# A change to a kernel

A Trainium2 kernel in raw Bass. Each change is traced through the code before it is run; then its result is given, and at the end why.

## The inputs

From the reference program:

~~~python
kernel_name = 'mk_gps_d1_gnn_r8_09e7db'
~~~

The reference program's inputs, by name, type and shape:

~~~text
x: float32 [6250, 512]
src: int32 [100000]
dst: int32 [100000]
L0_gnn_W_src: float32 [512, 512]
L0_gnn_b_src: float32 [512]
L0_gnn_W_dst: float32 [512, 512]
L0_gnn_b_dst: float32 [512]
L0_gnn_W_val: float32 [512, 512]
L0_gnn_b_val: float32 [512]
L0_gnn_attn_l: float32 [8, 64]
L0_gnn_attn_r: float32 [8, 64]
L0_mix_Wq: float32 [512, 512]
L0_mix_Wk: float32 [512, 512]
L0_mix_Wv: float32 [512, 512]
L0_mix_Wo: float32 [512, 512]
L0_mix_omega_q: float32 [64, 64]
L0_mix_omega_k: float32 [64, 64]
L0_ffn_gate_w: float32 [1, 512, 8]
L0_ffn_experts: float32 [8, 512, 512]
~~~

## The kernel

This version passes the check below. Parts that the changes do not touch are left out, as marked.

~~~python
import concourse.bass as bass
from concourse import mybir
from contextlib import ExitStack
FP32 = mybir.dt.float32
INT32 = mybir.dt.int32
BF16 = mybir.dt.bfloat16
ALU = mybir.AluOpType
ACT = mybir.ActivationFunctionType
AX = mybir.AxisListType
N, D = 6250, 512
E = 100000
H, F = 8, 64
P = 125
T = N // P
ET = E // P
KC = D // 128
GT = 2 * P
G = N // GT
C = H // 2
NCH = 16
CL = E // NCH
CT = CL // P
X = 8
CAP = N // X
SLOT = 112
XT = 7
# ... lines 27 to 32 stand in the diff
MIDS = ET // TOPS
TB = 4
NB = -(-CT // TB)
EPS_LN = 1e-5
EPS_PHI = 1e-8
FCLAMP = 50.0
FAR = -1.0e30
BITS = 30
SINK = 8
SCALE = F ** -0.5
class Steps:
    def __init__(self, eng, sem, passed=None):
        self.passed = passed
        self.eng, self.sem, self.base, self.n, self.i, self.per = eng, sem, 0, 0, 0, 0
    def loop(self, i, per):
        if self.per == 0:
            self.base += self.n
        self.n, self.i, self.per = 0, i, per
    def end(self, trips):
        assert self.n == self.per, (self.n, self.per)
        self.base, self.n, self.i, self.per = self.base + trips * self.per, 0, 0, 0
    def done(self, ins, apart=False):
        self.n += 1
        ins.then_inc(self.sem, 1)
        self.eng.wait_ge(self.sem, self.i * self.per + self.base + self.n)
        if apart:
            self.eng.sem_inc(self.passed, 1)
def trips(eng, n, trip):
# ... lines 61 to 77 stand in the diff
              Wq, Wk, Wv, Wo, omega_q, omega_k, gate_w, experts, out):
    ctx = ExitStack()
    with ctx:
        def sb(name, shape, dt=FP32):
            return ctx.enter_context(nc.sbuf_tensor(name, shape, dt))
        def sem(name):
            return ctx.enter_context(nc.semaphore(name))
        def dram(name, shape):
            return nc.dram_tensor(name, shape, FP32, kind="Internal").ap()
        el_tab = dram("el_tab", (N, H))
        er_tab = dram("er_tab", (N, H))
        val_tab = dram("val_tab", (N, D))
        xm_tab = dram("xm_tab", (N, D))
        x1_tab = dram("x1_tab", (N, D))
# ... lines 92 to 94 left out
        xs_tab = dram("xs_tab", (ROWS, D))
        y_tab = dram("y_tab", (ROWS + 1, D))
# ... lines 97 to 103 left out
        acc = R1[0:P, 0:T * D].rearrange("p (t n) -> p t n", t=T)
        accd = R1[0:P, T * D:T * D + T * H].rearrange("p (t h) -> p t h", t=T)
# ... lines 106 to 109 left out
        ring = R2[0:P, 6400:6400 + RING * D].rearrange("p (s n) -> p s n", s=RING)
# ... lines 111 to 116 left out
        exp_w = R2[:, 0:X * KC * D].rearrange("p (e k n) -> p e k n", e=X, k=KC)
# ... lines 118 to 132 left out
        before = sb("before", [128, 128])
# ... lines 134 to 140 left out
        eps = sb("eps", [128, 1])
# ... lines 142 to 145 left out
        work = sb("work", [128, 6400])
        pring = work[0:P, 6072:6072 + 2 * HR * H].rearrange("p (a n) -> p a n", a=2)
        def wk(a, n):
            return work[:, a:a + n]
        x_in = [wk(1024 * b, 1024).rearrange("p (j n) -> p j n", j=2) for b in range(2)]
        xn = [wk(2048 + 1024 * b, 1024).rearrange("p (j n) -> p j n", j=2) for b in range(2)]
        elr_sb = [wk(a_, 32).rearrange("p (j n) -> p j n", j=2) for a_ in (4096, 6200)]
        st6 = wk(4128, 12).rearrange("p (j n) -> p j n", j=2)
        mv = wk(4140, 4).rearrange("p (j n) -> p j n", j=2)
        std = wk(4144, 2)
        rstd = wk(4146, 2)
        xT1 = [wk(4200 + 1000 * b, 1000) for b in range(2)]
        xT13 = [a_.rearrange("p (k n) -> p k n", k=KC) for a_ in xT1]
        xT = [wk(1000 * b, 1000).rearrange("p (k n) -> p k n", k=KC) for b in range(2)]
        ts = wk(2000, 1000)
        ts3 = ts.rearrange("p (k n) -> p k n", k=KC)
        ts2 = wk(3000, 1000)
        ts23 = ts2.rearrange("p (k n) -> p k n", k=KC)
        phi = wk(4000, 1024).rearrange("p (j n) -> p j n", j=2)
        vext = wk(5024, 1032).rearrange("p (j c n) -> p j c n", j=2, c=C)
        nk = wk(6056, 16).rearrange("p (j n) -> p j n", j=2)
        vout = R2[0:P, 14592:15616].rearrange("p (j n) -> p j n", j=2)
        rq = wk(2000, 1000)
        attnT = wk(3000, 1000)
        attnT3 = attnT.rearrange("p (k n) -> p k n", k=KC)
        xm = wk(0, 1024).rearrange("p (j n) -> p j n", j=2)
        cand = wk(0, 64).rearrange("p (k c) -> p k c", k=NCH)
        candv = wk(64, 32)
        ends = wk(96, 4)
        cfl = wk(100, 2)
        onehot = [wk(2112 + 128 * s, P) for s in range(2)]
        absd = [wk(2368 + 128 * s, P) for s in range(2)]
        iota_f = wk(2624, P)
        one125 = wk(2750, 1)
        zrow = wk(2752, D)
# ... lines 181 to 188 stand in the diff
        gK, gA, gB, sel, win, pre, cnt_t, keep = [work[0:P, a_:a_ + T * X]
                                                  for a_ in (5100, 2600, 2200, 3000, 3400, 4000, 4400, 5500)]
        slot_s = sb("slot_s", [P, T], INT32)
        slot_g = sb("slot_g", [P, T], INT32)
        rcnt = sb("rcnt", [P, T])
        noff = sb("noff", [P, T])
        tb = [sb(f"tb{i}", [P, T]) for i in range(3)]
        sm = sb("sm", [P, 8, X])
        smi = sb("smi", [P, 4, X], INT32)
        xs = [R1[0:SLOT, D * s:D * (s + 1)] for s in range(2)]
        xsT = [R1[:, 1024 + 448 * s:1472 + 448 * s] for s in range(2)]
        ys = [R1[0:SLOT, 2048 + D * s:2560 + D * s] for s in range(2)]
        yg = [R1[0:P, 3072 + D * s:3584 + D * s] for s in range(NF)]
        xf = [R1[0:P, 3072 + D * (NF + s):3584 + D * (NF + s)] for s in range(NF)]
        ps = ctx.enter_context(nc.psum_tensor("ps", [128, 8, 512], FP32))
        def two(b, rows=128):
            return ps[0:rows, b:b + 2, 0:500]
        def chunk(b, k, lo, n, rows=128):
            return ps[0:rows, b + k // 2, (k % 2) * GT + lo:(k % 2) * GT + lo + n]
# ... lines 208 to 222 stand in the diff
        xT_kept = [sem(f"xT_kept{b}") for b in range(2)]
        xT_loaded = [sem(f"xT_loaded{b}") for b in range(2)]
        val_written = [sem(f"val_written{j}") for j in range(2)]
        xm_in = [sem(f"xm_in{j}") for j in range(2)]
        xm_out = [sem(f"xm_out{j}") for j in range(2)]
        logits_in = [sem(f"logits_in{h_}") for h_ in range(2)]
        gathered = [sem(f"gathered{q}") for q in range(4)]
        xs_loaded = [sem(f"xs_loaded{s}") for s in range(2)]
# ... lines 231 to 234 left out
        def rows(tab, t):
            return tab[bass.ds(t * P, P), :]
        block = ctx.enter_context(nc.Block())
        @block.sync
        def _(sp_):
# ... lines 240 to 248 left out
            def load_x(g, b, used):
                if used is not None:
                    eng.wait_ge(S["xn_ready"], used)
                for j in range(2):
                    eng.dma_start(x_in[b][0:P, j, :], rows(x, 2 * g + j)).then_inc(x_loaded[b], 16)
            def keep_xT(g, b):
                eng.wait_ge(S["xnT_ready"], g + 1)
                eng.dma_start(xnT_all[:, :, bass.ds(g * GT, GT)], xT13[b]).then_inc(xT_kept[b], 16)
            el_v = el_tab.rearrange("(t p) h -> p t h", p=P)
            er_v = er_tab.rearrange("(t p) h -> p t h", p=P)
            def store_logits(g, b):
                eng.wait_ge(S["elr_ready"], g + 1)
                eng.dma_start(el_v[:, bass.ds(2 * g, 2), :], elr_sb[b][0:P, :, 0:H]).then_inc(elr_written[b], 16)
                eng.dma_start(er_v[:, bass.ds(2 * g, 2), :], elr_sb[b][0:P, :, H:2 * H]).then_inc(elr_written[b], 16)
            load_x(0, 0, None)
            def trip(i):
                load_x(2 * i + 1, 1, 4 * i)
                keep_xT(2 * i, 0)
                if not isinstance(i, int):
# ... lines 268 to 270 left out
                if not isinstance(i, int):
# ... lines 272 to 299 left out
            def load_xT(g, b, used):
                if used is not None:
                    eng.wait_ge(S["v_psum"], used)
                eng.dma_start(xT[b], xnT_all[:, :, bass.ds(g * GT, GT)]).then_inc(xT_loaded[b], 16)
            def store_val(g, b):
                for j in range(2):
                    eng.wait_ge(S["vg_read"], 2 * g + j + 1)
                    eng.dma_start(rows(val_tab, 2 * g + j), vout[:, j, :]).then_inc(val_written[j], 16)
# ... lines 308 to 321 left out
            def trip(g):
                for j in range(2):
                    eng.wait_ge(xm_out[j], 16 * g)
                    eng.dma_start(xm[0:P, j, :], rows(x, 2 * g + j)).then_inc(xm_in[j], 16)
                for j in range(2):
                    eng.wait_ge(S["xm_ready"], 2 * g + j + 1)
                    eng.dma_start(rows(xm_tab, 2 * g + j), xm[0:P, j, :]).then_inc(xm_out[j], 16)
# ... lines 329 to 336 left out
            eng.dma_start(ends_tab, ends).then_inc(S["ends_written"], 16)
            eng.wait_ge(S["ends_written"], 16)
            with nc.allow_non_contiguous_dma(reason="ends of chunks"):
                for c in range(NCH):
                    eng.dma_start(cand[H * c:H * c + H, :, :], ends_tab.rearrange("(k h) c -> h k c", h=H)).then_inc(S["ends_written"], 16)
            eng.wait_ge(S["segmax_ready"], 1)
            def hold(sem_, value):
                eng.wait_ge(sem_, value)
# ... lines 345 to 361 stand in the diff
            eng.wait_ge(S["block_summed"], T)
            for e_ in range(X):
                eng.dma_start(exp_w[:, e_, :, :], experts[e_].rearrange(wv4, p=128)).then_inc(S["experts_loaded"], 16)
            eng.wait_ge(S["scattered"], 16 * T)
            def load_xs(n, s, used):
                if used is not None:
                    eng.wait_ge(S["xs_transposed"], used)
                eng.dma_start(xs[s], xs_tab[bass.ds(n * SLOT, SLOT), :]).then_inc(xs_loaded[s], 16)
            def store_y(n, s):
                eng.wait_ge(S["y_ready"], n + 1)
                eng.dma_start(y_tab[bass.ds(n * SLOT, SLOT), :], ys[s]).then_inc(y_out[s], 16)
# ... lines 373 to 383 left out
            eng.wait_ge(S["x1_kept"], 16 * T)
            def trip(i):
                for s in range(NF):
                    eng.wait_ge(out_done[s], 16 * i)
                    eng.dma_start(xf[s], rows(x1_tab, NF * i + s)).then_inc(xf_loaded[s], 16)
                for s in range(NF):
                    eng.wait_ge(S["out_ready"], NF * i + s + 1)
                    eng.dma_start(rows(out, NF * i + s), xf[s]).then_inc(out_done[s], 16)
# ... lines 392 to 395 left out
        def _(eng):
            st = Steps(eng, S["pool_step"], S["pool_passed"])
# ... lines 398 to 404 left out
            st.done(eng.memset(eps[:, :], EPS_LN))
# ... lines 406 to 415 left out
            eng.dma_start(tops, dstT[0, :].partition_broadcast(P)).then_inc(S["tops_loaded"], 16)
            st.done(eng.memset(look, 0.0))
            eng.dma_start(er_starts.rearrange("(p r) h -> p (r h)", p=P), look).then_inc(S["tops_loaded"], 16)
# ... lines 419 to 421 left out
            eng.sem_inc(S["node_ready"], 1)
            for n, tab_ in enumerate((dstT[0:1, :].rearrange("o (a b) -> (o a) b", b=MIDS), dst.rearrange("(a b) -> a b", b=P))):
                w_ = tab_.shape[1]
                eng.wait_ge(S["row_ready"], n + 1)
                for t in range(T):
                    eng.indirect_dma_start(out=look[:, w_ * t:w_ * t + w_].bitcast(INT32), out_offset=None, in_=tab_,
                                           in_offset=bass.IndirectOffsetOnAxis(ap=slot_g[:, t:t + 1], axis=0)).then_inc(S["looked_up"], 16)
# ... lines 429 to 435 left out
            eng.indirect_dma_start(out=sm[0:NCH, 0, :], out_offset=None, in_=er_tab[:, :],
                                   in_offset=bass.IndirectOffsetOnAxis(ap=smi[0:NCH, 0, 0:1], axis=0)).then_inc(S["chunk_er"], 16)
# ... lines 438 to 441 left out
            eng.wait_ge(S["chunk_er"], 16)
# ... lines 443 to 474 left out
            eng.sem_inc(S["logits_kept"], 1)
# ... lines 476 to 483 left out
            eng.sem_inc(S["iota_ready"], 1)
            zb = zrow[0:P, :]
            eng.dma_start(xs_tab[N:ROWS, :], zb[0:ROWS - N, :]).then_inc(S["zero_written"], 16)
            eng.dma_start(y_tab[ROWS:ROWS + 1, :], zb[0:1, :]).then_inc(S["zero_written"], 16)
            for j in range(2):
                eng.wait_ge(val_written[j], 16 * G)
            eng.wait_ge(S["weights_kept"], NB)
            def quarter(i, q):
                eng.wait_ge(S["tile_free"], RING * i + 4 * q + 4)
# ... lines 493 to 497 left out
            def report(q, n):
                eng.wait_ge(gathered[q], 64 * n)
                eng.sem_inc(S["vals_ready"], 4)
            def trip(i):
                eng.dma_start(rows(xs_tab, i), zb).then_inc(S["zero_written"], 16)
# ... lines 503 to 514 left out
            eng.wait_ge(S["zero_written"], 16 * (T + 2))
            eng.wait_ge(S["slots_ready"], 1)
            eng.wait_ge(S["xn2_kept"], T)
            for t in range(T):
                eng.indirect_dma_start(out=xs_tab[:, :], out_offset=bass.IndirectOffsetOnAxis(ap=slot_s[:, t:t + 1], axis=0),
                                       in_=acc[:, t, :], in_offset=None,
                                       bounds_check=ROWS - 1, oob_is_err=False).then_inc(S["scattered"], 16)
# ... lines 522 to 524 left out
            for t in range(T):
                if t >= NF:
                    eng.wait_ge(S["out_ready"], t - NF + 1)
# ... lines 528 to 531 left out
        def _(pe):
            pe.sem_inc(S["tile_free"], RING)
            pe.sem_inc(S["onehot_free"], 2)
            pe.sem_inc(S["acc_free"], 2)
# ... lines 536 to 538 left out
            pe.wait_ge(S["welr_ready"], 1)
# ... lines 540 to 546 left out
            def turn(g, b, copied):
                if copied is not None:
                    pe.wait_ge(S["xnT_ready"], copied)
                for j in range(2):
# ... lines 551 to 553 left out
                    last.then_inc(S["xn_transposed"], 1)
# ... lines 555 to 571 left out
            pe.wait_ge(S["v_ones"], 1)
            def group(g, b, u):
                pe.wait_ge(xT_loaded[b], 16 * (u + 1))
                pe.wait_ge(S["fq_read"], g)
# ... lines 576 to 578 left out
                last.then_inc(S["kt_psum"], 1)
                pe.wait_ge(S["lq_read"], g)
                def values(j):
# ... lines 582 to 584 left out
                    last.then_inc(S["vg_psum"], 1)
                    pe.wait_ge(S["v_copied"], 2 * g + j)
# ... lines 587 to 589 left out
                def scores_k(j):
                    pe.wait_ge(S["fk_read"], 4 * g + 2 * j)
# ... lines 592 to 594 left out
                    last.then_inc(S["fk_psum"], 1)
                values(0)
                pe.wait_ge(S["kt_copied"], 2 * g + 2)
# ... lines 598 to 602 left out
                last.then_inc(S["qt_psum"], 1)
                values(1)
                pe.wait_ge(S["phi_ready"], 2 * g + 2)
                pe.wait_ge(S["v_copied"], 2 * g + 2)
                pe.wait_ge(S["kv_added"], g)
# ... lines 608 to 611 left out
                last.then_inc(S["kv_psum"], 1)
                pe.wait_ge(S["qt_copied"], 2 * g + 2)
                for c in range(C):
                    last = mm(chunk(0, c, 0, GT), omq[:, :], ts3[:, c, :])
                last.then_inc(S["fq_psum"], 1)
# ... lines 617 to 625 left out
            pe.wait_ge(S["kvb_ready"], 8)
            pe.wait_ge(S["phiq_ready"], G)
            pe.wait_ge(S["wo_loaded"], 16)
            def attention(g):
# ... lines 630 to 634 left out
                last.then_inc(S["qkv_psum"], 1)
# ... lines 636 to 649 left out
            pe.wait_ge(S["logits_kept"], 1)
            pe.wait_ge(S["ert_loaded"], 16)
            for first, tab_, b0, copied in ((0, ELP, 0, "el_t_copied"), (NB, ert, 2, "er_t_copied")):
                for k in range(NB):
# ... lines 654 to 658 left out
                    last.then_inc(S["seg_t_psum"], 1)
            pe.wait_ge(S["negdst_ready"], 1)
            pe.wait_ge(S["iota_ready"], 1)
            mm(ps[0:T, 4, 0:ET // 2], ones[0:1, 0:T], negdst[0:1, :].rearrange("p (u s) -> p u s", s=2)[:, :, 0]).then_inc(S["f_psum"], 1)
            pe.wait_ge(S["cmp_ready"], 1)
            mm(ps[0:1, 5, 0:T], cnt[0:T, 1:2], ident[0:T, 0:T]).then_inc(S["hi_psum"], 1)
            for k in range(NB):
                pe.wait_ge(S["weights_ready"], k + 1)
                if k >= 2:
                    pe.wait_ge(S["weights_kept"], k - 1)
                for g in range(TB * k, min(TB * k + TB, CT)):
                    last = pe.transpose(ps[0:P, 6 + k % 2, (g % TB) * 128:(g % TB) * 128 + 128], scan_x[:, g * P:g * P + P], ident[:, :])
                last.then_inc(S["weights_psum"], 1)
            pe.wait_ge(S["hi_ready"], 1)
            pe.wait_ge(S["weights_kept"], NB)
            zb16 = zrow.bitcast(BF16)
            def block_sums(c):
                lo = pe.value_load(hi_tab[0:1, bass.ds(c, 1)], min_val=0, max_val=ET // 2 - 1)
                hi = pe.value_load(hi_tab[0:1, bass.ds(c + 1, 1)], min_val=0, max_val=ET // 2 - 1)
                a = c % 2
                pe.wait_ge(S["acc_free"], c + 1)
                o512 = ps[0:P, bass.ds(2 * a, 1), :].rearrange("p a n -> p (a n)")
                o8 = ps[0:P, bass.ds(2 * a + 1, 1), 0:H].rearrange("p a n -> p (a n)")
                mm(o512, zb16[0:1, 0:P], zb16[0:1, 0:D], True, False)
                mm(o8, zb16[0:1, 0:P], zb16[0:1, 0:H], True, False)
                def tiles(u, lastone):
                    for s in range(2):
                        pe.wait_ge(S["msg_ready"], 2 * u + s + 1)
                        pe.wait_ge(S["onehot_ready"], 2 * (u + c) + s + 1)
                        stop = lastone and s == 1
                        m = mm(o512, onehot[s][0:P, :], ring[:, bass.ds((2 * u + s) % RING, 1), :].rearrange("p a n -> p (a n)"), False, stop)
                        if not lastone:
                            m.then_inc(S["tile_free"], 1)
                        mm(o8, onehot[s][0:P, :], EW[:, bass.ds(2 * u + s, 1), :].rearrange("p a n -> p (a n)"), False, stop)\
                            .then_inc(S["onehot_free"], 1)
                with pe.If(lo < hi):
                    with pe.Fori(lo, hi) as u:
                        tiles(u, False)
                tiles(hi, True)
            def gates(t):
                pe.wait_ge(S["xT6_ready"], t + 1)
                pe.wait_ge(S["gate_read"], t)
                for k in range(KC):
                    last = mm(ps[0:P, 6, 0:X], xT63[:, k, :], gw[:, k, :], k == 0, k == KC - 1)
                last.then_inc(S["gate_psum"], 1)
            def turn_xn2(t):
                pe.wait_ge(S["xn2_ready"], t + 1)
                pe.wait_ge(S["xT6_ready"], t)
# ... lines 707 to 720 stand in the diff
            trips(pe, SINK, trip)
            def trip(i):
                pe.wait_ge(S["cnt_ready"], i + 1)
                mm(ps[0:P, 1, 0:X], ones[0:P, 0:P], sm[:, 1, :]).then_inc(S["cnt_psum"], 1)
            trips(pe, BITS + 1, trip)
            for r in range(2):
                pe.wait_ge(S["pre_ready"], r + 1)
                mm(ps[0:P, 2, 0:T * X], before[0:P, 0:P], win)
                mm(ps[0:P, 3, 0:T * X], ones[0:P, 0:P], win).then_inc(S["pre_psum"], 1)
            pe.wait_ge(S["experts_loaded"], 16 * X)
            def routed(n, s, e_):
                pe.wait_ge(xs_loaded[s], 16 * (n // 2 + 1))
                pe.wait_ge(S["xsT_copied"], n)
                for k in range(KC):
                    last = pe.transpose(ps[:, 4 + s, k * SLOT:k * SLOT + SLOT], xs[s][:, 128 * k:128 * k + 128], ident[0:SLOT, 0:SLOT])
                last.then_inc(S["xs_transposed"], 1)
                pe.wait_ge(S["xsT_copied"], n + 1)
                pe.wait_ge(S["y_ready"], n)
                for k in range(KC):
                    last = mm(ps[0:SLOT, 6 + s, :], xsT[s][:, k * SLOT:k * SLOT + SLOT],
                              exp_w[:, bass.ds(e_, 1), k, :].rearrange("p a n -> p (a n)"), k == 0, k == KC - 1)
                last.then_inc(S["y_psum"], 1)
# ... lines 743 to 747 left out
        def _(act):
            st = Steps(act, S["act_step"])
            fn = act.activation
            act.wait_ge(S["consts_ready"], 2)
            def deviation(g):
                for j in range(2):
                    act.wait_ge(S["var_ready"], 2 * g + j + 1)
                    fn(std[0:P, j:j + 1], mv[0:P, j, 1:2], ACT.Sqrt, bias=eps[0:P, :]).then_inc(S["std_ready"], 1)
            def copy_xT(g, b, kept):
                act.wait_ge(S["xn_transposed"], 2 * g + 2)
# ... lines 758 to 760 left out
                fn(xT1[b], two(2 * b), ACT.Copy).then_inc(S["xnT_ready"], 1)
# ... lines 762 to 766 left out
            with act.Fori(1, G // 2) as i:
# ... lines 768 to 776 left out
            def group(g):
                act.wait_ge(S["kt_psum"], g + 1)
                act.wait_ge(S["phiq_ready"], g)
                fn(ts, two(0), ACT.Copy, scale=SCALE).then_inc(S["kt_copied"], 1)
                fn(ts2, two(0), ACT.Square, scale=SCALE).then_inc(S["kt_copied"], 1)
                def v_copy(j):
                    act.wait_ge(S["v_psum"], 2 * g + j + 1)
                    act.wait_ge(S["kv_psum"], g)
                    fn(vext[0:P, j, :, 0:128], ps[0:P, 3, :].rearrange("p (c n) -> p c n", c=C), ACT.Copy).then_inc(S["v_copied"], 1)
                v_copy(0)
                for j in range(2):
                    act.wait_ge(S["fk_read"], 4 * g + 2 * j + 2)
                    fn(phi[0:P, j, :], phi[0:P, j, :], ACT.Exp).then_inc(S["kexp_done"], 1)
                    fn(nk[0:P, j, :], nk[0:P, j, :], ACT.Exp, scale=-0.5).then_inc(S["kexp_done"], 1)
                act.wait_ge(S["qt_psum"], g + 1)
                act.wait_ge(S["fk_psum"], 2 * g + 2)
                fn(ts, two(0), ACT.Copy, scale=SCALE).then_inc(S["qt_copied"], 1)
                fn(ts2, two(0), ACT.Square, scale=SCALE).then_inc(S["qt_copied"], 1)
                v_copy(1)
                act.wait_ge(S["fq_read"], g + 1)
                fn(ts, ts, ACT.Exp).then_inc(S["qexp_done"], 1)
                act.wait_ge(S["lq_read"], g + 1)
                fn(ts2, ts2, ACT.Exp, scale=-0.5).then_inc(S["qexp_done"], 1)
# ... lines 800 to 802 left out
            for k in range(NB):
                act.wait_ge(S["seg_t_psum"], k + 1)
                n = min(TB, CT - TB * k) * P
                fn(scan_e[:, TB * k * P:TB * k * P + n], ps[:, k % 2, 0:n], ACT.Copy).then_inc(S["el_t_copied"], 1)
            act.wait_ge(S["dst_read"], 1)
            m3 = scan_m.rearrange("q (p g) -> q g p", g=CT)
            for k in range(NB):
                act.wait_ge(S["seg_t_psum"], NB + k + 1)
                n = min(TB, CT - TB * k)
                fn(m3[:, TB * k:TB * k + n, :], ps[:, 2 + k % 2, 0:n * P].rearrange("q (g p) -> q g p", g=n), ACT.Copy).then_inc(S["er_t_copied"], 1)
            for k in range(NB):
                act.wait_ge(S["shifted"], k + 1)
                x_ = scan_x[:, TB * k * P:min(TB * k * P + TB * P, CL)]
                fn(x_, x_, ACT.Exp).then_inc(S["weights_ready"], 1)
            act.wait_ge(S["iota_ready"], 1)
            act.wait_ge(S["hi_ready"], 1)
            def onehots(u, c):
                for s in range(2):
                    k2 = 2 * (u + c) + s
                    fn(absd[s][0:P, :], iota_f[0:P, :], ACT.Abs, bias=negdst[:, bass.ds(2 * u + s, 1)]).then_inc(S["act_step"], 1)
# ... lines 823 to 834 stand in the diff
                    onehots(hi, c + 1)
                return hi
            def copy_sums(c, hi):
                act.wait_ge(S["onehot_free"], 2 * (hi + c) + 2 + 2)
                a = c % 2
                fn(acc[:, bass.ds(c, 1), :].rearrange("p a n -> p (a n)"), ps[0:P, bass.ds(2 * a, 1), :].rearrange("p a n -> p (a n)"), ACT.Copy)\
                    .then_inc(S["block_summed"], 1)
                fn(accd[:, bass.ds(c, 1), :].rearrange("p a n -> p (a n)"), ps[0:P, bass.ds(2 * a + 1, 1), 0:H].rearrange("p a n -> p (a n)"), ACT.Copy)\
# ... lines 843 to 864 stand in the diff
                    act.wait_ge(S["xs_transposed"], n + 1)
                    act.wait_ge(S["y_psum"], n)
                    fn(xsT[s], ps[:, 4 + s, 0:KC * SLOT], ACT.Copy).then_inc(S["xsT_copied"], 1)
            trips(act, X * XT // 2, trip)
        @block.vector
        def _(v):
            st = Steps(v, S["dve_step"], S["dve_passed"])
            v.wait_ge(S["elr_params"], 96)
            for w_, a_, o_ in ((s_wsrc, s_al, 0), (s_wdst, s_ar, H)):
                st.done(v.tensor_tensor(out=s_prod, in0=w_, in1=a_.unsqueeze(1).to_broadcast([128, KC, D]), op=ALU.mult))
                st.done(v.tensor_reduce(out=welr[:, :, o_:o_ + H], in_=s_prod.rearrange("p k (h f) -> p k h f", h=H), axis=AX.X, op=ALU.add))
            for b_, a_, o_ in ((s_bs, s_al, 0), (s_bd, s_ar, H)):
                st.done(v.tensor_tensor(out=b_, in0=b_, in1=a_, op=ALU.mult))
                st.done(v.tensor_reduce(out=belr[:, o_:o_ + H], in_=b_[0:P, :].rearrange("p (h f) -> p h f", h=H), axis=AX.X, op=ALU.add))
            v.sem_inc(S["welr_ready"], 1)
            def norm(g, b, u):
                v.wait_ge(x_loaded[b], 32 * (u + 1))
                for j in range(2):
                    st.done(v.bn_stats(out=st6[0:P, j, :], in_=x_in[b][0:P, j, :]), apart=True)
                    v.bn_aggr(out=mv[0:P, j, :], in_=st6[0:P, j, :]).then_inc(S["var_ready"], 1)
                for j in range(2):
                    v.wait_ge(S["std_ready"], 2 * g + j + 1)
                    st.done(v.reciprocal(rstd[0:P, j:j + 1], std[0:P, j:j + 1]))
                    v.tensor_scalar(xn[b][0:P, j, :], x_in[b][0:P, j, :], mv[0:P, j, 0:1], rstd[0:P, j:j + 1], ALU.subtract, ALU.mult)\
# ... lines 889 to 894 left out
            def trip(i):
                st.loop(i, 8)
                for b in range(2):
                    v.wait_ge(S["xn_transposed"], 4 * i)
                    norm(2 * i + b, b, i)
                    if not isinstance(i, int) or i > 0:
# ... lines 901 to 908 left out
            def first_top():
                v.wait_ge(S["node_ready"], 1)
                v.wait_ge(S["tops_loaded"], 32)
# ... lines 912 to 916 left out
            def first_tile():
                v.wait_ge(S["looked_up"], 16 * T)
# ... lines 919 to 923 left out
            def first_edge():
                v.wait_ge(S["looked_up"], 32 * T)
# ... lines 926 to 952 left out
            v.wait_ge(S["xn_transposed"], 2 * G - 2)
# ... lines 954 to 961 left out
            v.memset(vext[:, :, :, 128:129], 1.0).then_inc(S["v_ones"], 1)
            v.wait_ge(S["val_params"], 32)
            v.wait_ge(S["consts_ready"], 2)
            def trip(g):
                st.loop(g, 3)
                def values(j):
                    v.wait_ge(S["vg_psum"], 2 * g + j + 1)
# ... lines 969 to 971 left out
                for j in range(2):
                    v.wait_ge(S["fk_psum"], 2 * g + j + 1)
                    v.wait_ge(S["kv_psum"], g)
                    v.tensor_scalar(phi[0:P, j, :], ps[0:P, 4, :], FCLAMP, None, ALU.min).then_inc(S["fk_read"], 1)
                    v.tensor_scalar(nk[0:P, j, :], ps[0:P, 7, 0:H], EPS_PHI * EPS_PHI, None, ALU.max).then_inc(S["fk_read"], 1)
                for j in range(2):
                    v.wait_ge(S["kexp_done"], 4 * g + 2 * j + 2)
                    st.done(v.tensor_scalar(nk[0:P, j, :], nk[0:P, j, :], EPS_PHI, None, ALU.max))
                    p3 = phi[0:P, j, :].rearrange("p (h m) -> p h m", h=H)
                    v.tensor_tensor(out=p3, in0=p3, in1=nk[0:P, j, :].unsqueeze(2).to_broadcast([P, H, F]), op=ALU.mult)\
                        .then_inc(S["phi_ready"], 1)
                values(1)
                v.wait_ge(S["kv_psum"], g + 1)
                v.wait_ge(S["kv_added"], g)
                v.tensor_tensor(out=kvacc[:, :, :], in0=kvacc[:, :, :], in1=ps[:, 5:7, 0:258], op=ALU.add).then_inc(S["kv_added"], 1)
                v.wait_ge(S["fq_psum"], g + 1)
                v.tensor_scalar(ts, two(0), FCLAMP, None, ALU.min).then_inc(S["fq_read"], 1)
                v.wait_ge(S["lq_psum"], g + 1)
                v.tensor_scalar(ts2, two(2), EPS_PHI * EPS_PHI, None, ALU.max).then_inc(S["lq_read"], 1)
                v.wait_ge(S["qexp_done"], 2 * g + 2)
                st.done(v.tensor_scalar(ts2, ts2, EPS_PHI, None, ALU.max))
                v.tensor_tensor(out=xnT_all[:, :, bass.ds(g * GT, GT)], in0=ts3, in1=ts23, op=ALU.mult).then_inc(S["phiq_ready"], 1)
            trips(v, G, trip)
            st.end(G)
            v.wait_ge(S["kv_added"], G)
            kv4 = kvacc[:, :, :].rearrange("p b (q n) -> p (b q) n", n=129)
            for r in range(2):
                h_ = slice(F * r, F * r + F)
                for c in range(C):
                    v.tensor_copy(kob[h_, c, h_], kv4[h_, c, 128:129].to_broadcast([F, F])).then_inc(S["dve_misc"], 1)
                v.tensor_copy(kvb[h_, :, h_], kv4[h_, :, h_]).then_inc(S["kvb_ready"], 4)
            v.wait_ge(S["dve_misc"], 2 * C)
            def divide(g):
                v.wait_ge(S["qkv_psum"], g + 1)
# ... lines 1006 to 1024 left out
            v.sem_inc(S["negdst_ready"], 1)
            v.wait_ge(S["dst_loaded"], 16 * NCH)
            st.done(v.tensor_copy(scan_d, scan_m.bitcast(INT32)))
            v.sem_inc(S["dst_read"], 1)
            st.done(v.tensor_tensor(out=scan_p[:, 1:CL], in0=scan_d[:, 1:CL], in1=scan_d[:, 0:CL - 1], op=ALU.is_equal))
            st.done(v.memset(scan_p[:, 0:1], 0.0))
            v.wait_ge(S["er_t_copied"], NB)
            st.done(v.tensor_tensor_scan(out=scan_x, data0=scan_p[:, 0:CL], data1=scan_m, initial=0.0, op0=ALU.mult, op1=ALU.add))
            v.wait_ge(S["el_t_copied"], NB)
            st.done(v.tensor_tensor(out=scan_x, in0=scan_x, in1=scan_e, op=ALU.add))
            st.done(v.scalar_tensor_tensor(out=scan_x, in0=scan_x, scalar=0.2, in1=scan_x, op0=ALU.mult, op1=ALU.max))
            st.done(v.tensor_scalar(scan_p[:, 0:CL], scan_p[:, 0:CL], -1.0, -FAR, ALU.add, ALU.mult))
# ... lines 1037 to 1042 left out
            v.wait_ge(S["f_psum"], 1)
            v.wait_ge(S["iota_ready"], 1)
# ... lines 1045 to 1047 left out
            v.sem_inc(S["cmp_ready"], 1)
            v.wait_ge(S["hi_psum"], 1)
            st.done(v.memset(hi_tab[0:1, 0:1], 0))
            st.done(v.tensor_copy(hi_tab[0:1, 1:T + 1], ps[0:1, 5, 0:T]))
            v.sem_inc(S["hi_ready"], 1)
            v.wait_ge(S["ends_written"], 16 * (NCH + 1))
            cd = cand.rearrange("p k (a b) -> p (k a) b", b=2)
            for side, edge in ((0, scan_d[:, 0:1]), (1, scan_d[:, CL - 1:CL])):
                st.done(v.tensor_scalar(candv, cd[:, :, 0], edge, FAR, ALU.not_equal, ALU.mult))
                st.done(v.tensor_tensor(out=candv, in0=candv, in1=cd[:, :, 1], op=ALU.add))
                st.done(v.tensor_reduce(out=cfl[:, side:side + 1], in_=candv, axis=AX.X, op=ALU.max))
                st.done(v.tensor_scalar(scan_m, scan_d, edge, FAR, ALU.not_equal, ALU.mult))
                st.done(v.scalar_tensor_tensor(out=scan_e, in0=scan_m, scalar=cfl[:, side:side + 1], in1=scan_e, op0=ALU.add, op1=ALU.max))
            v.sem_inc(S["segmax_ready"], 1)
            for k in range(NB):
                lo_, hi_ = TB * k * P, min(TB * k * P + TB * P, CL)
                v.tensor_tensor(out=scan_x[:, lo_:hi_], in0=scan_x[:, lo_:hi_], in1=scan_e[:, lo_:hi_], op=ALU.subtract)\
                    .then_inc(S["shifted"], 1)
            ew_v = EW.rearrange("p (c g) h -> p g c h", c=NCH)
            for k in range(NB):
                v.wait_ge(S["weights_psum"], k + 1)
                n = min(TB, CT - TB * k)
                v.tensor_copy(ew_v[:, TB * k:TB * k + n, :, :], ps[0:P, 6 + k % 2, 0:n * 128].rearrange("p (g c h) -> p g c h", g=n, c=NCH))\
                    .then_inc(S["weights_kept"], 1)
            v.wait_ge(S["weights_kept"], NB)
            def messages(u):
                for s in range(2):
                    v.wait_ge(S["vals_ready"], 2 * u + s + 1)
                    r3 = ring[:, bass.ds((2 * u + s) % RING, 1), :].rearrange("p a (h f) -> p (a h) f", h=H)
                    w_ = EW[:, bass.ds(2 * u + s, 1), :].rearrange("p a h -> p (a h)").unsqueeze(2).to_broadcast([P, H, F])
                    v.tensor_tensor(out=r3, in0=r3, in1=w_, op=ALU.mult).then_inc(S["msg_ready"], 1)
            def block_messages(c):
                lo = v.value_load(hi_tab[0:1, bass.ds(c, 1)], min_val=0, max_val=ET // 2 - 1)
                hi = v.value_load(hi_tab[0:1, bass.ds(c + 1, 1)], min_val=0, max_val=ET // 2 - 1)
                with v.If(lo < hi):
                    with v.Fori(lo, hi) as u:
                        messages(u + 1)
            def read_gates(t):
# ... lines 1086 to 1099 stand in the diff
                st.done(v.tensor_scalar(den[0:P, :], accd[:, bass.ds(t, 1), :].rearrange("p a n -> p (a n)"), 1e-16, None, ALU.max))
                st.done(v.reciprocal(den[0:P, :], den[0:P, :]))
                v.wait_ge(S["block_summed"], t + 1)
                a3 = a1.rearrange("p (h f) -> p h f", h=H)
                st.done(v.tensor_tensor(out=a3, in0=a3, in1=den[0:P, :].unsqueeze(2).to_broadcast([P, H, F]), op=ALU.mult))
                v.wait_ge(S["xm_back"], 16 * (t + 1))
                v.tensor_tensor(out=slot_of(t), in0=slot_of(t), in1=a1, op=ALU.add).then_inc(S["x1_ready"], 1)
# ... lines 1107 to 1126 stand in the diff
                return a_.rearrange("p (t e) -> p e t", e=X)
            def over_t(a_):
                return a_.unsqueeze(1).to_broadcast([P, T, X])
            def over_e(a_):
                return a_.unsqueeze(2).to_broadcast([P, T, X])
            sa, sr, lose = tb[0], tb[1], tb[2]
            v.wait_ge(S["gate_read"], T)
            st.done(v.memset(sa[:, :], 1.0))
            def trip(i):
                st.loop(i, 6)
                st.done(v.tensor_tensor(out=te(gB), in0=te(gK), in1=over_e(sa[:, :]), op=ALU.mult))
                st.done(v.tensor_reduce(out=sm[:, 0, :], in_=et(gB), axis=AX.X, op=ALU.add))
                v.sem_inc(S["col_ready"], 1)
                v.wait_ge(S["col_psum"], i + 1)
                st.done(v.reciprocal(sm[:, 2, :], ps[0:P, 0, 0:X]))
                st.done(v.tensor_tensor(out=te(gB), in0=te(gK), in1=over_t(sm[:, 2, :]), op=ALU.mult))
                st.done(v.tensor_reduce(out=sr[:, :], in_=te(gB), axis=AX.X, op=ALU.add))
                st.done(v.reciprocal(sa[:, :], sr[:, :]))
            trips(v, SINK, trip)
            st.end(SINK)
            st.done(v.tensor_tensor(out=te(gA), in0=te(gB), in1=over_e(sa[:, :]), op=ALU.mult))
# ... lines 1148 to 1150 left out
            def trip(i):
                st.loop(i, 6)
# ... lines 1153 to 1155 left out
                v.sem_inc(S["cnt_ready"], 1)
                v.wait_ge(S["cnt_psum"], i + 1)
                st.done(v.scalar_tensor_tensor(out=hit, in0=ps[0:P, 1, 0:X], scalar=float(CAP), in1=bit, op0=ALU.is_ge, op1=ALU.mult))
                st.done(v.tensor_tensor(out=cur, in0=cur, in1=hit, op=ALU.bitwise_or))
                st.done(v.tensor_scalar(bit, bit, 0.5, None, ALU.mult))
# ... lines 1161 to 1166 left out
            v.sem_inc(S["cnt_ready"], 1)
            v.wait_ge(S["cnt_psum"], BITS + 1)
            st.done(v.tensor_scalar(sm[:, 3, :], ps[0:P, 1, 0:X], -1.0, float(CAP), ALU.mult, ALU.add))
# ... lines 1170 to 1172 left out
            def rank(r):
                v.sem_inc(S["pre_ready"], 1)
                v.wait_ge(S["pre_psum"], r + 1)
# ... lines 1176 to 1200 left out
            v.sem_inc(S["slots_ready"], 1)
            def trip(i):
                for s in range(2):
                    n = 2 * i + s
                    v.wait_ge(S["y_psum"], n + 1)
                    v.wait_ge(y_out[s], 16 * i)
                    v.tensor_copy(ys[s], ps[0:SLOT, 6 + s, :]).then_inc(S["y_ready"], 1)
            trips(v, X * XT // 2, trip)
            def trip(i):
                for s in range(NF):
                    v.wait_ge(yg_loaded[s], 16 * (i + 1))
                    v.wait_ge(xf_loaded[s], 16 * (i + 1))
                    v.scalar_tensor_tensor(out=xf[s], in0=yg[s], scalar=rcnt[:, bass.ds(NF * i + s, 1)], in1=xf[s], op0=ALU.mult, op1=ALU.add)\
                        .then_inc(S["out_ready"], 1)
# ... lines 1215 to 1236 left out
~~~

## The check

Each version is built for the chip and then run in the instruction-level simulator with its race detector on. The run must end, and the outputs must be finite and agree with the reference within bounds. A version can fail by a data race, a semaphore race, a deadlock, NaN or inf, wrong values, a read of memory that it has not written, or a refusal by the build. The simulator fills memory that was never written with NaN and refuses most reads of bytes that still belong to an earlier tile.

## Change 1, to the kernel above

~~~diff
--- before.py
+++ after.py
@@ -27,6 +27,7 @@
 XR = SLOT * XT
 ROWS = X * XR
 RING = 16
+LAG = 5
 NF = 5
 HR = 10
 TOPS = 25
@@ -61,17 +62,24 @@
     trip(0)
     with eng.Fori(1, n) as i:
         trip(i)
-def staggered(eng, step, steps=None):
-    for c in range(3):
-        step(c, True)
+def staggered(eng, stages, steps=None, per=0):
+    def step(c):
+        for n, f in stages:
+            if n <= c < T + n:
+                f(c - n)
+    for c in range(LAG):
+        step(c)
     if steps:
-        steps.n -= 15
-    with eng.Fori(3, T) as c:
-        step(c, True)
+        steps.n -= per * LAG
+    with eng.Fori(LAG, T) as c:
+        if steps:
+            steps.loop(c, per)
+        for n, f in stages:
+            f(c - n)
     if steps:
         steps.end(T)
-    for c in range(T, T + 3):
-        step(c, False)
+    for c in range(T, T + LAG):
+        step(c)
 def rev(a):
     return a[:, ::-1]
 def gps_layer(nc, x, srcT, dstT, dst, W_src, b_src, W_dst, b_dst, W_val, b_val, attn_l, attn_r,
@@ -181,8 +189,10 @@
         thr = wk(3266, 1)
         cmp = wk(3272, ET // 2)
         cnt = wk(3674, 2)
-        xmb = wk(0, 1024).rearrange("p (j n) -> p j n", j=2)
-        xn2b = wk(1024, D)
+        xmb = wk(0, 4 * D).rearrange("p (j n) -> p j n", j=4)
+        xn2b = wk(5500, D)
+        mvs = wk(6020, 4).rearrange("p (j n) -> p j n", j=2)
+        stds = wk(6024, 2)
         den = wk(4150, H)
         xT6 = wk(4200, 500)
         xT63 = xT6.rearrange("p (k n) -> p k n", k=KC)
@@ -208,15 +218,15 @@
         names = """elr_params omega_params xn_ready xnT_ready elr_ready idx_loaded val_params proj_params consts_ready
             row_ready er_back elr_psum v_psum vg_read lq_psum wo_loaded er_started ert_loaded xm_ready wo_psum
             attn_ready dst_loaded ends_ready ends_written segmax_ready sp_passed xm_back x1_ready x1_kept
-            xn2_ready block_summed experts_loaded scattered xs_transposed y_ready out_ready pool_step
-            pool_passed tops_loaded node_ready looked_up starts_moved chunk_er logits_kept iota_ready
-            zero_written weights_kept tile_free vals_ready slots_ready xn2_kept onehot_free acc_free welr_ready
-            xn_transposed v_ones fq_read kt_psum lq_read vg_psum v_copied fk_read fk_psum kt_copied qt_psum
-            phi_ready kv_added kv_psum qt_copied fq_psum kvb_ready phiq_ready qkv_psum seg_t_psum negdst_ready
-            f_psum cmp_ready hi_psum weights_ready weights_psum hi_ready msg_ready onehot_ready xT6_ready
-            gate_read gate_psum xn2_transposed col_ready col_psum cnt_ready cnt_psum pre_ready pre_psum
-            xsT_copied y_psum act_step var_ready std_ready kexp_done qexp_done el_t_copied dst_read er_t_copied
-            shifted dve_step dve_passed dve_misc""".split()
+            xn2_kept block_summed experts_loaded scattered xs_transposed y_ready out_ready pool_step pool_passed
+            tops_loaded node_ready looked_up starts_moved chunk_er logits_kept iota_ready zero_written
+            weights_kept tile_free vals_ready slots_ready onehot_free acc_free welr_ready xn_transposed v_ones
+            fq_read kt_psum lq_read vg_psum v_copied fk_read fk_psum kt_copied qt_psum phi_ready kv_added
+            kv_psum qt_copied fq_psum kvb_ready phiq_ready qkv_psum seg_t_psum negdst_ready f_psum cmp_ready
+            hi_psum weights_ready weights_psum hi_ready msg_ready onehot_ready xT6_ready gate_read gate_psum
+            xn2_ready xn2_transposed col_ready col_psum cnt_ready cnt_psum pre_ready pre_psum xsT_copied y_psum
+            act_step var_ready std_ready kexp_done qexp_done el_t_copied dst_read er_t_copied shifted dve_step
+            dve_passed dve_misc""".split()
         S = {n: sem(n) for n in names}
         x_loaded = [sem(f"x_loaded{b}") for b in range(2)]
         elr_written = [sem(f"elr_written{b}") for b in range(2)]
@@ -345,17 +355,18 @@
                 eng.sem_inc(S["sp_passed"], 1)
             def load_xm(t):
                 hold(S["xm_back"], 16 * t)
-                eng.dma_start(xmb[0:P, bass.ds(t % 2, 1), :].rearrange("p a n -> p (a n)"), rows(xm_tab, t)).then_inc(S["xm_back"], 16)
+                eng.dma_start(xmb[0:P, bass.ds(t % 4, 1), :].rearrange("p a n -> p (a n)"), rows(xm_tab, t)).then_inc(S["xm_back"], 16)
             def store_x1(t):
                 hold(S["x1_ready"], t + 1)
                 hold(S["x1_kept"], 16 * t)
-                eng.dma_start(rows(x1_tab, t), xmb[0:P, bass.ds(t % 2, 1), :].rearrange("p a n -> p (a n)")).then_inc(S["x1_kept"], 16)
-            load_xm(0)
-            load_xm(1)
-            store_x1(0)
-            with eng.Fori(2, T) as t:
-                hold(S["x1_kept"], 16 * (t - 1))
-                hold(S["xn2_ready"], t - 1)
+                eng.dma_start(rows(x1_tab, t), xmb[0:P, bass.ds(t % 4, 1), :].rearrange("p a n -> p (a n)")).then_inc(S["x1_kept"], 16)
+            for t in range(4):
+                load_xm(t)
+            for t in range(3):
+                store_x1(t)
+            with eng.Fori(4, T) as t:
+                hold(S["x1_kept"], 16 * (t - 3))
+                hold(S["xn2_kept"], t - 3)
                 load_xm(t)
                 store_x1(t - 1)
             store_x1(T - 1)
@@ -707,14 +718,7 @@
                 for k in range(KC):
                     last = pe.transpose(ps[:, 4, k * P:k * P + P], xn2b[0:P, 128 * k:128 * k + 128], ident[0:P, 0:P])
                 last.then_inc(S["xn2_transposed"], 1)
-            def step(c, sums):
-                if sums:
-                    block_sums(c)
-                if not isinstance(c, int) or c >= 3:
-                    gates(c - 3)
-                if not isinstance(c, int) or 2 <= c < T + 2:
-                    turn_xn2(c - 2)
-            staggered(pe, step)
+            staggered(pe, ((0, block_sums), (4, gates), (3, turn_xn2)))
             def trip(i):
                 pe.wait_ge(S["col_ready"], i + 1)
                 mm(ps[0:P, 0, 0:X], ones[0:P, 0:P], sm[:, 0, :]).then_inc(S["col_psum"], 1)
@@ -823,12 +827,18 @@
                     act.wait_ge(S["act_step"], k2 + c + 1)
                     act.wait_ge(S["onehot_free"], k2 + 1)
                     fn(onehot[s][0:P, :], absd[s][0:P, :], ACT.Relu, scale=-1.0, bias=1.0).then_inc(S["onehot_ready"], 1)
+            def copy_xn2(t):
+                act.wait_ge(S["xn2_transposed"], t + 1)
+                act.wait_ge(S["gate_psum"], t)
+                fn(xT6, ps[:, 4, 0:500], ACT.Copy).then_inc(S["xT6_ready"], 1)
             def block_onehots(c):
                 lo = act.value_load(hi_tab[0:1, bass.ds(c, 1)], min_val=0, max_val=ET // 2 - 1)
                 hi = act.value_load(hi_tab[0:1, bass.ds(c + 1, 1)], min_val=0, max_val=ET // 2 - 1)
                 with act.If(lo < hi):
                     with act.Fori(lo, hi) as u:
                         onehots(u + 1, c)
+                if not isinstance(c, int) or c >= 4:
+                    copy_xn2(c - 4)
                 fn(iota_f[0:P, :], iota_f[0:P, :], ACT.Identity, bias=one125[0:P, :]).then_inc(S["act_step"], 1)
                 act.wait_ge(S["act_step"], 2 * (hi + c) + 2 + c + 1)
                 if not isinstance(c, int) or c < T - 1:
@@ -843,22 +853,13 @@
                     .then_inc(S["acc_free"], 1)
             def deviation2(t):
                 act.wait_ge(S["var_ready"], T + t + 1)
-                fn(std[0:P, 0:1], mv[0:P, 0, 1:2], ACT.Sqrt, bias=eps[0:P, :]).then_inc(S["std_ready"], 1)
-            def copy_xn2(t):
-                act.wait_ge(S["xn2_transposed"], t + 1)
-                act.wait_ge(S["gate_psum"], t)
-                fn(xT6, ps[:, 4, 0:500], ACT.Copy).then_inc(S["xT6_ready"], 1)
-                fn(acc[:, bass.ds(t, 1), :].rearrange("p a n -> p (a n)"), xn2b[0:P, :], ACT.Copy).then_inc(S["xn2_kept"], 1)
-            def step(c, sums):
-                if sums:
-                    hi = block_onehots(c)
-                    copy_sums(c, hi)
-                if not isinstance(c, int) or 1 <= c < T + 1:
-                    deviation2(c - 1)
-                if not isinstance(c, int) or 2 <= c < T + 2:
-                    copy_xn2(c - 2)
+                fn(stds[0:P, bass.ds(t % 2, 1)], mvs[0:P, bass.ds(t % 2, 1), 1:2].rearrange("p a n -> p (a n)"), ACT.Sqrt, bias=eps[0:P, :])\
+                    .then_inc(S["std_ready"], 1)
             onehots(0, 0)
-            staggered(act, step)
+            def last_xn2(c):
+                if isinstance(c, int) and c >= T - 4:
+                    copy_xn2(c)
+            staggered(act, ((0, lambda c: copy_sums(c, block_onehots(c))), (2, deviation2), (4, last_xn2)))
             def trip(i):
                 for s in range(2):
                     n = 2 * i + s
@@ -1086,14 +1087,15 @@
                 v.wait_ge(S["gate_psum"], t + 1)
                 v.tensor_scalar(gK[:, bass.ds(t * X, X)], ps[0:P, 6, 0:X], 1e-10, None, ALU.max).then_inc(S["gate_read"], 1)
             def slot_of(t):
-                return xmb[0:P, bass.ds(t % 2, 1), :].rearrange("p a n -> p (a n)")
+                return xmb[0:P, bass.ds(t % 4, 1), :].rearrange("p a n -> p (a n)")
             def norm_x1(t):
                 v.wait_ge(S["std_ready"], T + t + 1)
-                st.done(v.reciprocal(rstd[0:P, 0:1], std[0:P, 0:1]))
+                st.done(v.reciprocal(rstd[0:P, 0:1], stds[0:P, bass.ds(t % 2, 1)]))
                 v.wait_ge(S["xn2_transposed"], t)
-                v.wait_ge(S["xn2_kept"], t)
-                v.tensor_scalar(xn2b[0:P, :], slot_of(t), mv[0:P, 0, 0:1], rstd[0:P, 0:1], ALU.subtract, ALU.mult)\
-                    .then_inc(S["xn2_ready"], 1)
+                mean = mvs[0:P, bass.ds(t % 2, 1), 0:1].rearrange("p a n -> p (a n)")
+                v.tensor_scalar(xn2b[0:P, :], slot_of(t), mean, rstd[0:P, 0:1], ALU.subtract, ALU.mult).then_inc(S["xn2_ready"], 1)
+                v.tensor_scalar(acc[:, bass.ds(t, 1), :].rearrange("p a n -> p (a n)"), slot_of(t), mean, rstd[0:P, 0:1],
+                                ALU.subtract, ALU.mult).then_inc(S["xn2_kept"], 1)
             def make_x1(t):
                 v.wait_ge(S["acc_free"], t + 3)
                 a1 = acc[:, bass.ds(t, 1), :].rearrange("p a n -> p (a n)")
@@ -1107,20 +1109,10 @@
                 v.wait_ge(S["x1_ready"], t + 1)
                 v.sem_inc(S["dve_passed"], 1)
                 st.done(v.bn_stats(out=st6[0:P, 0, :], in_=slot_of(t)), apart=True)
-                v.bn_aggr(out=mv[0:P, 0, :], in_=st6[0:P, 0, :]).then_inc(S["var_ready"], 1)
-            def step(c, sums):
-                if sums:
-                    block_messages(c)
-                if not isinstance(c, int) or c >= 3:
-                    read_gates(c - 3)
-                if not isinstance(c, int):
-                    st.loop(c, 5)
-                if not isinstance(c, int) or 2 <= c < T + 2:
-                    norm_x1(c - 2)
-                if not isinstance(c, int) or 1 <= c < T + 1:
-                    make_x1(c - 1)
+                st.done(v.bn_aggr(out=mv[0:P, 0, :], in_=st6[0:P, 0, :]))
+                v.tensor_copy(mvs[0:P, bass.ds(t % 2, 1), :].rearrange("p a n -> p (a n)"), mv[0:P, 0, :]).then_inc(S["var_ready"], 1)
             messages(0)
-            staggered(v, step, st)
+            staggered(v, ((0, block_messages), (3, norm_x1), (1, make_x1), (5, read_gates)), st, 6)
             def te(a_):
                 return a_.rearrange("p (t e) -> p t e", e=X)
             def et(a_):
~~~

### Trace

1. Hunks in order.
 - `LAG = 5` is new.
 - `staggered` takes `(lag, function)` stages: prologue c=0..4, loop 5..T-1, epilogue T..T+4, with T = 6250/125 = 50.
 - `xmb` grows to four slots, columns 0..2047. `xn2b` moves to 5500..6011; `mvs` is 6020..6023, `stds` 6024..6025.
 - The semaphore names are reordered; `xn2_ready` and `xn2_kept` both remain.
 - SP loads four `xm` slots ahead and gates on `xn2_kept`.
 - PE stages: block_sums 0, gates 4, turn_xn2 3.
 - ACT: `copy_xn2` moves inside `block_onehots`, `deviation2` has lag 2 through `mvs`/`stds`, and `last_xn2` covers the tail.
 - DVE: `acc` is now written by `norm_x1`, `bn_aggr` gains a copy into `mvs`, and the stages are 0, 3, 1, 5 with per=6.

2. Does the step counter balance? `norm_x1` has one `st.done`. `make_x1` has max, reciprocal, multiply, `bn_stats` and `bn_aggr`: five. That is 6, and the assertion in `end` holds. `steps.n -= per * LAG` takes off 30 and `loop` adds n to base. At c=5 the target is 30 + base0 + prologue − 30 + n, which is the true count. `end(T)` adds 300, and 300 − 30 = 45 trips × 6. The epilogue continues correctly. `block_messages` and `read_gates` call no `st.done`.

3. Stage coverage. The test `n <= c < T + n` gives block stages c=0..49. gates(0) falls at c=4, gates(49) at 53; read_gates(49) at 54, the last c. `copy_xn2` in `block_onehots`: c=4 copies 0, c=5..49 copy 1..45. `last_xn2` acts only on a Python int of at least T−4=46, so c=50..53 copy 46..49. At c=4 it receives 0 and does nothing; in the loop the index is no int. Each tile is copied once.

4. Can the engines block one another? Steady trip c:
 - ACT `copy_xn2(c-4)` waits `xn2_transposed` ≥ c−3, from turn_xn2(c−4) in PE trip c−1, and `gate_psum` ≥ c−4, from gates(c−5), also PE trip c−1.
 - PE trip c−1 needs `xT6_ready` ≥ c−4 (ACT trip c−1), norm_x1(c−4) (DVE trip c−1) and `gate_read` ≥ c−5 (read_gates(c−6), DVE trip c−1).
 - DVE trip c−1 needs std for c−4 (ACT trip c−2), copy_sums(c−2) (`acc_free` ≥ c+1, ACT trip c−2) and gates(c−6) (PE trip c−2).
 
 The copy sits after ACT's one-hot loop for block c, which produces tiles lo+1..hi, so PE can finish `block_sums(c)` and then take gates(c−4). Every edge goes to an earlier trip or an earlier place in the same one.

5. First trips. make_x1(0) is in DVE trip 1 after copy_sums(0) in ACT trip 0; deviation2(0) in ACT 2; norm_x1(0) in DVE 3; turn_xn2(0) in PE 3; copy_xn2(0) in ACT 4; gates(0) in PE 4; read_gates(0) in DVE 5. Last trips: PE 50 runs gates(46), wanting copy_xn2(46) in ACT 50, which wants turn_xn2(46) from PE 49. ACT 50 first runs deviation2(48), needing make_x1(48) from DVE 49. ACT 51 deviation2(49) needs make_x1(49) from DVE 50. Nothing closes into a cycle.

6. SP. Loads 0..3 each `hold` `xm_back` at 16t, then stores 0..2. At t=4 it holds `x1_kept` ≥ 16 and `xn2_kept` ≥ 1, loads slot 0 and stores 3. Generally load t reuses the slot of t−4; norm(t−4) gives `xn2_kept` = t−3 and store t−4 gives 16(t−3). Both are waited for. Could different DMAs meet a wait early? `store_x1(t)` is issued only after `x1_kept` ≥ 16t, so one store is in flight; `xm_back` is chained likewise. Progress: make_x1(4) is in DVE trip 5, while load 4 needs make_x1(2) and norm_x1(0), both DVE trip 3. No stall for ever.

7. `xn2_kept` is raised only by the second `tensor_scalar`, while the first also reads `slot_of(t)`. Is that first read covered? The Trainium skill's PSUM page says VectorE's queue is strict FIFO, and both run on DVE, the counted one later. The first also has its own consumer chain through `xn2_ready`. The load of t+4 therefore follows both reads.

8. `mvs` and `stds` have two slots. Does make_x1(t) overwrite a mean still needed? In trip c=t+1, norm_x1(t−2) precedes make_x1(t) on DVE and has waited for `std_ready` ≥ T+t−1, so ACT has read that slot. make_x1(t−1) uses the other slot. deviation2(t) overwrites `stds` only after `var_ready` ≥ T+t+1, raised after the reciprocal of t−2 was waited on. The mean reaches norm_x1(t) visibly: copy, `var_ready`, ACT, `std_ready`. The added `tensor_copy` reads `mv` after `st.done(v.bn_aggr(...))`.

9. The VectorE page warns that its DRAIN does not make same-engine read-after-write safe. `rstd` is under `st.done`, and `mv` is closed by step 8. `acc[:, t]` was read by the add raising `x1_ready`, which make_x1 waits for before norm_x1 overwrites it two trips later. `rstd` rewritten next trip is separated from its readers by the `st.done` waits in make_x1.

10. `xn2b`: norm_x1(t) waits `xn2_transposed` ≥ t; PE waits `xn2_ready` ≥ t+1. The removed wait on `xn2_kept` guarded ACT's read of `xn2b`, and that read is gone. `xT6` is rewritten after `gate_psum` ≥ t; bank 4 after `xT6_ready` ≥ t. Block sums use banks 0..3, gates bank 6, transposes bank 4; the handshakes on 4 and 6 keep engines apart.

11. Do the moved columns hit live data? `xmb` ends at 2048, below `onehot` at 2112. `cand`, `candv` and `cfl` at 0..101 are finished when `segmax_ready` is waited for, before the loads. Columns 1024..2047 held `xT`, `xm` and phase-one tiles, done earlier. `xn2b` lies between `gK` (5100..5499) and `mvs`; `pring` starts at 6072. `keep` overlaps `xn2b`, but belongs to the routing after `gate_read` reaches T, past the last transpose. No view overlaps at the same time.

12. Operand legality. `mvs[..., bass.ds(t % 2, 1), 0:1].rearrange("p a n -> p (a n)")` merges a size-one dimension, the same form as `ps[0:P, bass.ds(2 * a + 1, 1), 0:H]`. Dynamic [P,1] scalars occur already as `rcnt` and `negdst`. The two pointer scalars are both FP32, so they share a dtype, as the VectorE page requires. All start at partition 0 in SBUF. Pool waits `xn2_kept` ≥ T before scattering `acc`, and DVE raises it T times.

13. Values: `acc` receives the same subtract and multiply on the same slot, so the former copy is reproduced. Weighing: no fault found. The riskiest new access is the two-slot `mvs` write in make_x1(t); against ACT's read it is closed by `v.wait_ge(S["std_ready"], T + t + 1)` in norm_x1 two tiles earlier, ahead of it in the same trip, and against that norm_x1's own reads by the `st.done` waits in make_x1. What remains is register pressure from the added modulo expressions, which the printed lines do not decide. The forecast is a pass.

Verdict before the run: it passes the check (chance of passing: 85 in 100).

### Result

The version failed with a data race.

~~~text
RaceCondition: Single-core race (core 0)
WRITE(work) without proper synchronization with prior op READ(work) which is DVE instruction #2137, but this WRITE is only synchronized with DVE instructions through #2135.
Prior Instruction I-7482 : DVE TensorScalarPtr out=[dt.float32@R1_set+24576:[[26024, 125], [1, 512]]] in=[dt.float32@work_set:[[6400, 125], [1, 512]], dt.float32@work_set+6020:[[6400, 125], [1, 1]], dt.float32@work_set+4146:[[6400, 125], [1, 1]]] op0=AluOpType.subtract reverse0=False op1=AluOpType.mult reverse1=False apply_transpose=False is_tensor_scalar_addr=False is_scalar_tensor_tensor=False is_tensor_tensor_scan=False negate_second_output=False  update:S[xn2_kept]++1
Current Instruction I-7486 : DVE Reciprocal wait:S[std_ready]>=100 out=[dt.float32@work_set+4146:[[6400, 125], [1, 1]]] in=[dt.float32@work_set+6025:[[6400, 125], [1, 1]]]  update:S[dve_step]++1
~~~

## Trying a fix

The message sets the reciprocal into `rstd` (work+4146), waiting for `std_ready` 100 = T+t+1, so norm_x1(49), against DVE #2137, the second `tensor_scalar` of norm_x1(48): 24576 = 48·512. It reads `rstd` and raises `xn2_kept`. Synchronization reaches only #2135, which fits the earlier reciprocal's `st.done`. Step 9 relied on make_x1 standing between. With lag 1, make_x1(49) runs at c=50; norm_x1(48) and norm_x1(49) run at c=51 and c=52, with no `st.done` from make_x1 between. The lag of 3, with the dropped wait and the added reader, set it off. A repair must order the reciprocal after the preceding `xn2_kept` increment. Waiting inside norm_x1 covers every trip without changing `per`. `mv` and `mvs` have no make_x1 left to rewrite them there.

~~~diff
--- before.py
+++ after.py
@@ -1091,4 +1091,5 @@
             def norm_x1(t):
                 v.wait_ge(S["std_ready"], T + t + 1)
+                v.wait_ge(S["xn2_kept"], t)
                 st.done(v.reciprocal(rstd[0:P, 0:1], stds[0:P, bass.ds(t % 2, 1)]))
                 v.wait_ge(S["xn2_transposed"], t)
~~~

Before reciprocal t, exactly t second `tensor_scalar` instructions have been issued, so waiting for `xn2_kept` ≥ t covers the last reader of `rstd` and cannot block on later work. At t=0 it passes at once. The step count stays six. The wait uses the same expression as `xn2_transposed`, so added register pressure should be small. The reported race is at the last norm; a hidden fault could only lie in the routing after it, where `keep` reuses the columns of `xn2b`. Chance of passing: 90 in 100.

The patched version passed the check.

The run confirms that the ordering closes the reported race; the patched version was not run on a chip. It is a cure: the wait counts the last read. Three claims fail: "the dropped wait and the added reader" were not needed, since that wait followed the reciprocal and the new lags suffice; a repair need not order the reciprocal after that increment, since alternating the two columns of `rstd` by tile would also keep the last two norms apart (not run); a hidden fault could "only lie in the routing", though norm_x1(49)'s own `tensor_scalar` writes come earlier.

## Why change 1 failed

The message itself shows the rule of the check: program order on DVE does not order a write after an earlier read; a completion wait or an explicit drain must stand between them. Before the change the lags were 2 and 1, so the `st.done` waits of `make_x1` stood between every two tiles' norms. Whether a chip would go wrong here, the run does not show.

The trace in hindsight. Step 9 went wrong: "`rstd` rewritten next trip is separated from its readers by the `st.done` waits in make_x1." It assumed that `make_x1` runs in every trip containing `norm_x1`. Step 5 followed the last trips only for a cycle of waits, through ACT 51, and never listed DVE trips 51 and 52. Step 13 inherits the error when it names register pressure as all that remains.

The printed condition `if n <= c < T + n` with `(3, norm_x1), (1, make_x1)` decides it: `make_x1` runs for c = 1..50 and `norm_x1` for c = 3..52. Of the waits between the last two norms, `gate_psum` in `read_gates(46)` concerns an earlier tile, `std_ready` is met by way of `var_ready` from c = 50, and `xn2_transposed` comes after the reciprocal.

The removed `v.wait_ge(S["xn2_kept"], t)` counted ACT's copy out of `xn2b`, as step 10 says, and it stood after the reciprocal, so it did not order the overwrite of `rstd`. The patched version reuses its form for DVE's own read, ahead of the reciprocal.

Step 11 misplaces `xm`: it is `wk(0, 1024)`, columns 0..1023, so it never lay in 1024..2047; the slip has no part in this failure.

To carry over. When a change alters the lags of software-pipelined stages, list which stages run in each prologue and epilogue trip, and for each reused scratch slot find the wait, direct or through a chain, that orders its next writer after its last reader there, not only in the steady loop.
